# Serialise the constant-building instructions on the Pool queue in the fused attention and FFN kernel

A Trainium2 kernel in raw Bass for eight cores, reviewed for correctness before it was run.

## The reference

~~~python
import numpy as np
import jax
import jax.numpy as jnp
def _softmax(x, axis=-1):
    return jax.nn.softmax(x, axis=axis)
def _gelu(x):
    return jax.nn.gelu(x, approximate=True)
def _silu(x):
    return jax.nn.silu(x)
def _sigmoid(x):
    return jax.nn.sigmoid(x)
def _layernorm(x, axis=-1, eps=1e-5):
    m = jnp.mean(x, axis=axis, keepdims=True)
    v = jnp.var(x, axis=axis, keepdims=True)
    return (x - m) / jnp.sqrt(v + eps)
def _scatter_add(tgt, idx, src, axis=0):
    return tgt.at[idx].add(src)
def _segment_sum(src, seg, n):
    return jax.ops.segment_sum(src, seg, n)
kernel_name = 'mk_prb_d1_jaxref_1024_b75b6d'
def setup_inputs(seed: int = 0):
    np.random.seed(seed)
    _w = jnp.asarray
    def _L0_attn_setup():
        import jax, jax.numpy as jnp
        import numpy as np
        import math
        E = 1024
        H = 16
        D = 32
        DEPTH = 12
        LAMBDA_INIT = 0.8 - 0.6 * math.exp(-0.3 * DEPTH)
        B, T = (4, 1024)
        EPS = 1e-05
        key = jax.random.key(seed)
        ks = jax.random.split(key, 10)
        s = 0.02
        return {'x': jax.random.normal(ks[0], (B, T, E), jnp.float32), 'Wq': jax.random.normal(ks[1], (E, E), jnp.float32) * s, 'Wk': jax.random.normal(ks[2], (E, E), jnp.float32) * s, 'Wv': jax.random.normal(ks[3], (E, E), jnp.float32) * s, 'Wo': jax.random.normal(ks[4], (E, E), jnp.float32) * s, 'lambda_q1': jax.random.normal(ks[5], (D,), jnp.float32) * 0.1, 'lambda_k1': jax.random.normal(ks[6], (D,), jnp.float32) * 0.1, 'lambda_q2': jax.random.normal(ks[7], (D,), jnp.float32) * 0.1, 'lambda_k2': jax.random.normal(ks[8], (D,), jnp.float32) * 0.1, 'g': jnp.ones((2 * D,), jnp.float32)}
    _L0_attn_in = _L0_attn_setup()
    def _L0_ffn_setup():
        import jax, jax.numpy as jnp
        import numpy as np
        D_IN, D_HID = (1024, 4096)
        def _ternary(key, shape):
            return jax.random.randint(key, shape, -1, 2).astype(jnp.float32)
        def _tlin(x, w, s):
            return jnp.einsum('bsi,oi->bso', x, w) * s
        key = jax.random.key(seed)
        ks = jax.random.split(key, 12)
        inv = lambda fan: 1.0 / np.sqrt(fan).astype(np.float32)
        return {'x': jax.random.normal(ks[0], (4, 2048, D_IN), dtype=jnp.float32), 'w1_w': _ternary(ks[1], (D_HID, D_IN)), 'w1_s': jax.random.uniform(ks[2], (D_HID,), dtype=jnp.float32) * inv(D_IN), 'w2_w': _ternary(ks[3], (D_HID, D_IN)), 'w2_s': jax.random.uniform(ks[4], (D_HID,), dtype=jnp.float32) * inv(D_IN), 'h1_w': _ternary(ks[5], (D_HID, D_HID)), 'h1_s': jax.random.uniform(ks[6], (D_HID,), dtype=jnp.float32) * inv(D_HID), 'h2_w': _ternary(ks[7], (D_HID, D_HID)), 'h2_s': jax.random.uniform(ks[8], (D_HID,), dtype=jnp.float32) * inv(D_HID), 'w3_w': _ternary(ks[9], (D_IN, D_HID)), 'w3_s': jax.random.uniform(ks[10], (D_IN,), dtype=jnp.float32) * inv(D_HID)}
    _L0_ffn_in = _L0_ffn_setup()
    _d = {
        "L0_attn_x": _L0_attn_in["x"],
        "L0_attn_Wq": _L0_attn_in["Wq"],
        "L0_attn_Wk": _L0_attn_in["Wk"],
        "L0_attn_Wv": _L0_attn_in["Wv"],
        "L0_attn_Wo": _L0_attn_in["Wo"],
        "L0_attn_lambda_q1": _L0_attn_in["lambda_q1"],
        "L0_attn_lambda_k1": _L0_attn_in["lambda_k1"],
        "L0_attn_lambda_q2": _L0_attn_in["lambda_q2"],
        "L0_attn_lambda_k2": _L0_attn_in["lambda_k2"],
        "L0_attn_g": _L0_attn_in["g"],
        "L0_ffn_w1_w": _L0_ffn_in["w1_w"],
        "L0_ffn_w1_s": _L0_ffn_in["w1_s"],
        "L0_ffn_w2_w": _L0_ffn_in["w2_w"],
        "L0_ffn_w2_s": _L0_ffn_in["w2_s"],
        "L0_ffn_h1_w": _L0_ffn_in["h1_w"],
        "L0_ffn_h1_s": _L0_ffn_in["h1_s"],
        "L0_ffn_h2_w": _L0_ffn_in["h2_w"],
        "L0_ffn_h2_s": _L0_ffn_in["h2_s"],
        "L0_ffn_w3_w": _L0_ffn_in["w3_w"],
        "L0_ffn_w3_s": _L0_ffn_in["w3_s"],
    }
    _x0 = _d["L0_attn_x"]
    _d["L0_attn_x"] = jax.random.normal(jax.random.fold_in(jax.random.key(seed), 1), (4, 4096, 1024), dtype=_x0.dtype)
    del _x0
    return _d
def reference(L0_attn_x, L0_attn_Wq, L0_attn_Wk, L0_attn_Wv, L0_attn_Wo, L0_attn_lambda_q1, L0_attn_lambda_k1, L0_attn_lambda_q2, L0_attn_lambda_k2, L0_attn_g, L0_ffn_w1_w, L0_ffn_w1_s, L0_ffn_w2_w, L0_ffn_w2_s, L0_ffn_h1_w, L0_ffn_h1_s, L0_ffn_h2_w, L0_ffn_h2_s, L0_ffn_w3_w, L0_ffn_w3_s):
    def _L0_attn_ref(x, Wq, Wk, Wv, Wo, lambda_q1, lambda_k1, lambda_q2, lambda_k2, g):
        import jax, jax.numpy as jnp
        import numpy as np
        import math
        E = 1024
        H = 16
        D = 32
        DEPTH = 12
        LAMBDA_INIT = 0.8 - 0.6 * math.exp(-0.3 * DEPTH)
        B, T = (4, 1024)
        EPS = 1e-05
        b, t, _ = x.shape
        scaling = D ** (-0.5)
        q = (x @ Wq.T).reshape(b, t, 2 * H, D).transpose(0, 2, 1, 3) * scaling
        k = (x @ Wk.T).reshape(b, t, 2 * H, D).transpose(0, 2, 1, 3)
        v = (x @ Wv.T).reshape(b, t, H, 2 * D).transpose(0, 2, 1, 3)
        aw = jnp.einsum('bhqd,bhkd->bhqk', q, k)
        aw = jnp.nan_to_num(aw)
        aw = jax.nn.softmax(aw.astype(jnp.float32), axis=-1).astype(q.dtype)
        lam1 = jnp.exp(jnp.sum(lambda_q1 * lambda_k1))
        lam2 = jnp.exp(jnp.sum(lambda_q2 * lambda_k2))
        lam = lam1 - lam2 + LAMBDA_INIT
        aw = aw.reshape(b, H, 2, t, t)
        aw = aw[:, :, 0] - lam * aw[:, :, 1]
        attn = jnp.einsum('bhqk,bhkd->bhqd', aw, v)
        attn = attn * jax.lax.rsqrt(jnp.mean(attn * attn, axis=-1, keepdims=True) + EPS) * g
        attn = attn * (1.0 - LAMBDA_INIT)
        attn = attn.transpose(0, 2, 1, 3).reshape(b, t, H * 2 * D)
        return attn @ Wo.T
    def _L0_ffn_ref(x, w1_w, w1_s, w2_w, w2_s, h1_w, h1_s, h2_w, h2_s, w3_w, w3_s):
        import jax, jax.numpy as jnp
        import numpy as np
        D_IN, D_HID = (1024, 4096)
        def _ternary(key, shape):
            return jax.random.randint(key, shape, -1, 2).astype(jnp.float32)
        def _tlin(x, w, s):
            return jnp.einsum('bsi,oi->bso', x, w) * s
        h = jax.nn.silu(_tlin(x, w1_w, w1_s)) * _tlin(x, w2_w, w2_s)
        h = jax.nn.gelu(_tlin(h, h1_w, h1_s), approximate=False)
        h = jax.nn.gelu(_tlin(h, h2_w, h2_s), approximate=False)
        return _tlin(h, w3_w, w3_s)
    x = L0_attn_x
    xn = _layernorm(x, axis=-1)
    x = x + _L0_attn_ref(xn, L0_attn_Wq, L0_attn_Wk, L0_attn_Wv, L0_attn_Wo, L0_attn_lambda_q1, L0_attn_lambda_k1, L0_attn_lambda_q2, L0_attn_lambda_k2, L0_attn_g) + _L0_ffn_ref(xn, L0_ffn_w1_w, L0_ffn_w1_s, L0_ffn_w2_w, L0_ffn_w2_s, L0_ffn_h1_w, L0_ffn_h1_s, L0_ffn_h2_w, L0_ffn_h2_s, L0_ffn_w3_w, L0_ffn_w3_s)
    return x
~~~

## The kernel before

This version failed with a data race:

~~~text
RaceCondition: Serialization hazard (Pool instruction with Q7 core 0 writing SBUF partitions 64-79 then Pool instruction with Q7 core 4 writing SBUF partitions 64-79): the earlier instruction is Pool instruction #15 and engine Pool is only synchronized with Pool instructions through #13 when the current instruction issues; two Q7 cores both reading, or both writing, the same 16 SBUF partitions at the same time can corrupt data and hang the Pool engine (seen on trn2 hardware). Make the Pool engine wait for the earlier instruction's completion before it issues the current one.
Earlier instruction:
I-34647 :  PL Memset out=[dt.bfloat16@band_set+10273:[[160, 64], [1, 1]]] mode=Const constant=16256  update:S[s_pool]++1
Current instruction:
I-34648 :  PL Memset out=[dt.bfloat16@halves_set:[[128, 128], [1, 128]]] mode=Const constant=0  update:S[s_pool]++1
~~~

~~~python
import math
import contextlib
import numpy as np
import concourse.bass as bass
import concourse.mybir as mybir
from concourse.bass_utils import run_bass_kernel_spmd
F32 = mybir.dt.float32
BF16 = mybir.dt.bfloat16
AF = mybir.ActivationFunctionType
OP = mybir.AluOpType
AX = mybir.AxisListType.X
SEQ, OWN, DM = 4096, 2048, 1024
NG = 8
NQC = 4
NKT = 32
QT = 512
LAMBDA_INIT = 0.8 - 0.6 * math.exp(-0.3 * 12)
ONE_M_LI = 1.0 - LAMBDA_INIT
QK_SCALE = 32.0 ** -0.25
EPS = 1e-5
Z_SHIFT = 40
TAIL_FILL = 110
GELU_BATCH = 4
GELU_BOOST = 12
class Sem:
    __slots__ = ("h", "n")
    def __init__(self, h):
        self.h = h
        self.n = 0
class Lane:
    def __init__(self, name, sem):
        self.name = name
        self.sem = sem
        self.q = []
        self.passed = {}
    def _waits(self, after):
        out = []
        for tok in after:
            if tok is None:
                continue
            s, v = tok
            if v <= 0 or self.passed.get(id(s), 0) >= v:
                continue
            self.passed[id(s)] = v
            out.append((s, v))
        return out
    def op(self, fn, after=(), mark=True):
        waits = self._waits(after)
        if mark:
            self.sem.n += 1
        self.q.append((waits, fn, (self.sem, 1) if mark else None))
        return (self.sem, self.sem.n) if mark else None
    def dma(self, fn, sem, after=()):
        waits = self._waits(after)
        sem.n += 16
        self.q.append((waits, fn, (sem, 16)))
        return (sem, sem.n)
    def hold(self, after):
        waits = self._waits(after)
        if waits:
            self.q.append((waits, None, None))
    def body(self):
        def run(eng):
            for waits, fn, inc in self.q:
                for s, v in waits:
                    eng.wait_ge(s.h, v)
                if fn is None:
                    continue
                ins = fn(eng)
                if inc is not None:
                    ins.then_inc(inc[0].h, inc[1])
        return run
class Ring:
    def __init__(self, aps, sems=None):
        self.aps = aps
        self.sems = sems
        self.free = [() for _ in aps]
        self.i = -1
    def take(self):
        self.i = (self.i + 1) % len(self.aps)
        return self.i, self.aps[self.i], self.free[self.i]
def build():
    nc = bass.Bass("TRN2", target_bir_lowering=False)
    D = nc.dram_tensor
    x_d = D("x", [SEQ, DM], F32, kind="ExternalInput").ap()
    wq_d = D("wqm", [128, 8192], F32, kind="ExternalInput").ap()
    wk_d = D("wkm", [2, 128, 4096], F32, kind="ExternalInput").ap()
    wv_d = D("wvm", [2, 128, 4096], F32, kind="ExternalInput").ap()
    wo_d = D("wom", [2, 128, 4096], F32, kind="ExternalInput").ap()
    w12_d = D("w12m", [16, 128, 4096], F32, kind="ExternalInput").ap()
    h1_d = D("h1m", [32, 128, 4096], F32, kind="ExternalInput").ap()
    h2_d = D("h2m", [32, 128, 4096], F32, kind="ExternalInput").ap()
    w3_d = D("w3m", [8, 128, 4096], F32, kind="ExternalInput").ap()
    sc_d = D("scales", [128, 128], F32, kind="ExternalInput").ap()
    w3s_d = D("w3sb", [128, 1024], F32, kind="ExternalInput").ap()
    g_d = D("g128", [128, 1], F32, kind="ExternalInput").ap()
    lv_d = D("lamvec", [128, 128], F32, kind="ExternalInput").ap()
    out_d = D("out", [OWN, DM], F32, kind="ExternalOutput").ap()
    k_s = D("k_scr", [8, 128, 4096], BF16, kind="Internal").ap()
    v_s = D("v_scr", [8, 128, 4096], BF16, kind="Internal").ap()
    q_s = D("q_scr", [8, 128, 2048], BF16, kind="Internal").ap()
    a_s = D("a_scr", [3, 128, 16384], BF16, kind="Internal").ap()
    f_s = D("f_scr", [OWN, DM], F32, kind="Internal").ap()
    stack = contextlib.ExitStack()
    def sem(n):
        return Sem(stack.enter_context(nc.semaphore(n)))
    def sems(n, k):
        return [sem(f"{n}{i}") for i in range(k)]
    pe = Lane("tensor", sem("s_pe"))
    act = Lane("scalar", sem("s_act"))
    dve = Lane("vector", sem("s_dve"))
    pool = Lane("gpsimd", sem("s_pool"))
    sp = Lane("sync", sem("s_sp"))
    def A(n, s, d):
        return nc.alloc_sbuf_tensor(n, s, d).ap()
    identb = A("identb", [128, 128], BF16)
    band = A("band", [128, 160], BF16)
    halves = A("halves", [128, 128], BF16)
    ones64 = A("ones64", [128, 64], BF16)
    ones16 = A("ones16", [16, 128], F32)
    ident16 = A("ident16", [16, 16], F32)
    diag16 = A("diag16", [16, 16], F32)
    epsb = A("epsb", [128, 1], F32)
    zshb = A("zshb", [128, 1], F32)
    scl = A("scl", [128, 128], F32)
    s1s, s2s, h1s, h2s = (scl[:, 32 * i:32 * (i + 1)] for i in range(4))
    g128 = A("g128s", [128, 1], F32)
    g128s = A("g128sc", [128, 1], F32)
    lvs = A("lvs", [128, 128], F32)
    lmt = A("lmt", [128, 72], F32)
    lamb = A("lamb", [128, 1], F32)
    biasb = A("biasb", [128, 16], F32)
    kmx = A("kmx", [16, 8], F32)
    qmx = A("qmx", [16, 4], F32)
    mx2 = A("mx2", [16, 4], F32)
    kbuf = [A(f"kb{i}", [128, 2048], BF16) for i in range(2)]
    vbuf = [A(f"vb{i}", [128, 2048], BF16) for i in range(2)]
    qbuf = [A(f"qb{i}", [128, 512], BF16) for i in range(2)]
    wbuf = [A(f"wb{i}", [128, 4096], BF16) for i in range(5)]
    bufX = A("bufX", [128, 16384], BF16)
    wring = Ring(wbuf, sems("s_w", 5))
    def fetch_w(src):
        i, ap, free = wring.take()
        tok = pool.dma(lambda e, d=ap, s=src: e.dma_start(d, s), wring.sems[i], free)
        wring.free[i] = ()
        return i, ap, tok
    def drop_w(i, tok):
        wring.free[i] = (tok,)
    s_c = sems("s_c", 4)
    m = []
    m.append(pool.op(lambda e: e.memset(identb, 0.0)))
    t_id = pool.op(lambda e: e.affine_select(
        out=identb, in_=identb, compare_op=OP.not_equal, fill=1.0, base=0,
        pattern=[[-1, 128]], channel_multiplier=1), m)
    t_epsb = pool.op(lambda e: e.memset(epsb, EPS))
    wv = [fetch_w(wv_d[0]), fetch_w(wv_d[1])]
    wk = [fetch_w(wk_d[0]), fetch_w(wk_d[1])]
    s_wq = sem("s_wq")
    t_wq = pool.dma(lambda e: e.dma_start(bufX[:, 0:8192], wq_d), s_wq)
    t_m = pool.op(lambda e: e.memset(band, 0.0))
    pool.op(lambda e: e.memset(band[0:64, 32:33], 1.0), [t_m])
    t_band = pool.op(lambda e: e.memset(band[64:128, 33:34], 1.0), [t_m])
    t_m = pool.op(lambda e: e.memset(halves, 0.0))
    pool.op(lambda e: e.memset(halves[0:64, 0:64], 1.0), [t_m])
    pool.op(lambda e: e.memset(halves[64:128, 64:128], 1.0), [t_m])
    pool.op(lambda e: e.memset(ones64, 1.0))
    pool.op(lambda e: e.memset(ones16, 1.0))
    pool.op(lambda e: e.memset(zshb, Z_SHIFT * math.log(2.0)))
    t_m = pool.op(lambda e: e.memset(ident16, 0.0))
    t_const = pool.op(lambda e: e.affine_select(
        out=ident16, in_=ident16, compare_op=OP.not_equal, fill=1.0, base=0,
        pattern=[[-1, 16]], channel_multiplier=1), [t_m])
    t_scl = pool.dma(lambda e: e.dma_start(scl, sc_d), s_c[0])
    t_g = pool.dma(lambda e: e.dma_start(g128, g_d), s_c[1])
    t_lv = pool.dma(lambda e: e.dma_start(lvs, lv_d), s_c[2])
    top = contextlib.ExitStack()
    xn_own = top.enter_context(nc.sbuf_tensor("xn_own", [128, 16384], BF16)).ap()
    ph1 = contextlib.ExitStack()
    def S1(n, s, d):
        return ph1.enter_context(nc.sbuf_tensor(n, s, d)).ap()
    xoth = [S1(f"xoth{i}", [128, 4096], BF16) for i in range(2)]
    xt = Ring([S1(f"xt{i}", [128, 1024], F32) for i in range(4)], sems("s_xt", 4))
    xnb = Ring([S1(f"xnb{i}", [128, 1024], BF16) for i in range(3)])
    stg = Ring([S1(f"stg{i}", [128, 4096], BF16) for i in range(3)], sems("s_stg", 3))
    sqb = Ring([S1(f"sqb{i}", [128, 512], BF16) for i in range(4)])
    lnst = Ring([S1(f"lnst{i}", [128, 18], F32) for i in range(4)])
    pstat = [ph1.enter_context(nc.psum_tensor(f"pstat{i}", [128, 512], F32)).ap()
             for i in range(2)]
    ptr = Ring([ph1.enter_context(nc.psum_tensor(f"ptr{i}", [128, 512], F32)).ap().bitcast(BF16)
                for i in range(2)])
    ppj = Ring([ph1.enter_context(nc.psum_tensor(f"ppj{i}", [128, 512], F32)).ap()
                for i in range(4)])
    def own_blk(b):
        return xn_own[:, 4096 * b:4096 * (b + 1)]
    blk_tok = [[None] * 4 for _ in range(8)]
    oth_free = [(), ()]
    tiles = {}
    def ln_a(j):
        i, xap, free = xt.take()
        t_x = sp.dma(lambda e: e.dma_start(xap, x_d[128 * j:128 * (j + 1), :]), xt.sems[i], free)
        _, st, stfree = lnst.take()
        t0 = dve.op(lambda e: e.bn_stats(st[:, 0:6], xap[:, 0:512]), [t_x, *stfree])
        t1 = dve.op(lambda e: e.bn_stats(st[:, 6:12], xap[:, 512:1024]))
        t2 = dve.op(lambda e: e.bn_aggr(st[:, 12:14], st[:, 0:12]), [t1])
        t3 = act.op(lambda e: e.activation(st[:, 14:15], st[:, 13:14], AF.Ln, bias=epsb,
                                           scale=1.0), [t2, t_epsb])
        t4 = act.op(lambda e: e.activation(st[:, 15:16], st[:, 14:15], AF.Exp, scale=-0.5), [t3])
        tiles[j] = (i, xap, lnst.i, st, t4)
    def ln_b(j):
        i, xap, si, st, t_rs = tiles.pop(j)
        b, tt = divmod(j, 4)
        _, nb, nfree = xnb.take()
        t_n = dve.op(lambda e: e.tensor_scalar(nb, xap, st[:, 12:13], st[:, 15:16],
                                               OP.subtract, OP.mult), [t_rs, *nfree])
        xt.free[i] = (t_n,)
        lnst.free[si] = (t_n,)
        pi, pt, pfree = ptr.take()
        for c in range(8):
            t_t = pe.op(lambda e, c=c: e.transpose(pt[:, 128 * c:128 * (c + 1)],
                                                   nb[:, 128 * c:128 * (c + 1)], identb),
                        [t_n, t_id, *pfree] if c == 0 else (), mark=(c == 7))
        xnb.free[xnb.i] = (t_t,)
        dst = own_blk(b) if b < 4 else xoth[b % 2]
        wfree = oth_free[b % 2] if b >= 4 else ()
        t_e = act.op(lambda e: e.activation(
            dst.rearrange("p (c t) -> p c t", c=8)[:, :, 128 * tt:128 * (tt + 1)],
            pt.rearrange("p (c t) -> p c t", c=8), AF.Copy), [t_t, *wfree])
        ptr.free[pi] = (t_e,)
        blk_tok[b][tt] = t_e
    def ln_steps():
        for j in range(32):
            if j == 0:
                ln_a(0)
            if j + 1 < 32:
                ln_a(j + 1)
            ln_b(j)
            yield
    lns = ln_steps()
    stores = []
    stat_free = [(), ()]
    w_last = {}
    def proj_block(b):
        blk = (own_blk(b) if b < 4 else xoth[b % 2]).rearrange("p (c t) -> p c t", c=8)
        groups = []
        v_groups = [("v", tt, dh) for tt in range(4) for dh in range(2)]
        k_groups = [("k", g, 0) for g in range(8)]
        q_groups = [("q", g, 0) for g in range(8)] if b < 4 else []
        groups = v_groups + k_groups + q_groups if b == 0 else k_groups + q_groups + v_groups
        every = len(groups) // 4
        st_tiles = {}
        late = []
        def stage(kind):
            if kind not in st_tiles:
                i, ap, free = stg.take()
                st_tiles[kind] = (i, ap, free)
            return st_tiles[kind]
        def emit_stat(kind, g, sq_i, t_sq):
            p = pstat[0] if kind == "k" else pstat[1]
            sf = stat_free[0 if kind == "k" else 1]
            t = pe.op(lambda e: e.matmul(p, band[:, 32 - 2 * g:160 - 2 * g], sqb.aps[sq_i],
                                         start=(g == 0), stop=(g == 7)),
                      [t_sq, t_band, *(sf if g == 0 else ())])
            sqb.free[sq_i] = (t,)
            if g == 7:
                dst = kmx[:, b:b + 1] if kind == "k" else qmx[:, b:b + 1]
                t_r = dve.op(lambda e: e.reduce_max(dst, p[0:16, :], axis=AX), [t])
                stat_free[0 if kind == "k" else 1] = (t_r,)
                w_last["mx"] = t_r
        for n, (kind, a, dh) in enumerate(groups):
            pi, pp, pfree = ppj.take()
            toks = blk_tok[b] if kind != "v" else [blk_tok[b][a]]
            wt = {"k": [wk[0][2], wk[1][2]], "v": [wv[0][2], wv[1][2]], "q": [t_wq]}[kind]
            for ic in range(8):
                if kind == "v":
                    lhs = blk[:, ic, 128 * a:128 * (a + 1)]
                    o = 1024 * (ic % 4) + 512 * dh
                    rhs = wv[ic // 4][1][:, o:o + 512]
                else:
                    o = 1024 * (ic % 4) + 128 * a
                    lhs = (wk[ic // 4][1][:, o:o + 128] if kind == "k"
                           else bufX[:, 1024 * ic + 128 * a:1024 * ic + 128 * (a + 1)])
                    rhs = blk[:, ic, :]
                t_mm = pe.op(lambda e, lhs=lhs, rhs=rhs, ic=ic, pp=pp: e.matmul(
                    pp, lhs, rhs, start=(ic == 0), stop=(ic == 7)),
                    [*toks, *wt, *pfree] if ic == 0 else (), mark=(ic == 7))
            w_last[kind] = t_mm
            si, sap, sfree = stage(kind)
            if kind == "v":
                dst = sap.rearrange("p (g t d) -> p g t d", g=8, t=4)[:, 4 * dh:4 * dh + 4, a, :]
                t_e = dve.op(lambda e, dst=dst, pp=pp: e.tensor_copy(
                    dst, pp.rearrange("p (g d) -> p g d", g=4)), [t_mm, *sfree])
                ppj.free[pi] = (t_e,)
            else:
                dst = sap[:, 512 * a:512 * (a + 1)]
                t_e = act.op(lambda e, dst=dst, pp=pp: e.activation(dst, pp, AF.Copy,
                                                                    scale=QK_SCALE),
                             [t_mm, *sfree])
                ppj.free[pi] = (t_e,)
                _, sq, sqfree = sqb.take()
                t_sq = dve.op(lambda e, sq=sq, dst=dst: e.tensor_mul(sq, dst, dst),
                              [t_e, *sqfree])
                late.append((kind, a, sqb.i, t_sq))
            last_of = {"k": 7, "q": 7}.get(kind)
            if (kind == "v" and a == 3 and dh == 1) or a == last_of:
                if kind == "v":
                    t_s = sp.dma(lambda e, sap=sap: e.dma_start(
                        v_s[:, :, 512 * b:512 * (b + 1)].rearrange("g p t -> p g t"),
                        sap.rearrange("p (g t) -> p g t", g=8)), stg.sems[si], [t_e])
                else:
                    dd = k_s if kind == "k" else q_s
                    t_s = sp.dma(lambda e, sap=sap, dd=dd: e.dma_start(
                        dd[:, :, 512 * b:512 * (b + 1)].rearrange("g p t -> p g t"),
                        sap.rearrange("p (g t) -> p g t", g=8)), stg.sems[si], [t_e])
                stg.free[si] = (t_s,)
                stores.append(t_s)
            if len(late) > 2:
                emit_stat(*late.pop(0))
            if n % every == every - 1:
                next(lns, None)
        for x in late:
            emit_stat(*x)
        if b >= 4:
            oth_free[b % 2] = (w_last["k"], w_last["v"])
    for _ in range(4):
        next(lns)
    for b in range(8):
        proj_block(b)
    for kind, ws in (("v", wv), ("k", wk)):
        for w in ws:
            drop_w(w[0], w_last[kind])
    t = dve.op(lambda e: e.reduce_max(mx2[:, 0:1], kmx, axis=AX), [w_last["mx"]])
    t = dve.op(lambda e: e.reduce_max(mx2[:, 1:2], qmx, axis=AX))
    t = dve.op(lambda e: e.tensor_add(mx2[:, 2:3], mx2[:, 0:1], mx2[:, 1:2]), [t])
    t = dve.op(lambda e: e.tensor_single_scalar(mx2[:, 3:4], mx2[:, 2:3], -0.5, OP.mult), [t])
    t = dve.op(lambda e: e.tensor_scalar(diag16, ident16, mx2[:, 3:4], None, OP.mult),
               [t, t_const])
    pb = pstat[0][:, 0:16]
    t = pe.op(lambda e: e.matmul(pb, ones16, diag16, start=True, stop=True),
              [t, *stat_free[0]])
    t_bias = dve.op(lambda e: e.tensor_copy(biasb, pb), [t])
    t = dve.op(lambda e: e.tensor_mul(lmt[:, 0:32], lvs[:, 0:32], lvs[:, 32:64]), [t_lv])
    t2 = dve.op(lambda e: e.tensor_mul(lmt[:, 32:64], lvs[:, 64:96], lvs[:, 96:128]))
    t = dve.op(lambda e: e.reduce_sum(lmt[:, 64:65], lmt[:, 0:32], axis=AX), [t2])
    t = dve.op(lambda e: e.reduce_sum(lmt[:, 65:66], lmt[:, 32:64], axis=AX))
    t = act.op(lambda e: e.activation(lmt[:, 66:68], lmt[:, 64:66], AF.Exp), [t])
    t = dve.op(lambda e: e.tensor_sub(lmt[:, 68:69], lmt[:, 66:67], lmt[:, 67:68]), [t])
    t_lam = dve.op(lambda e: e.tensor_single_scalar(lamb, lmt[:, 68:69], LAMBDA_INIT, OP.add),
                   [t])
    t_gs = act.op(lambda e: e.activation(g128s, g128, AF.Copy, scale=ONE_M_LI), [t_g])
    ppj_last = [x for f in ppj.free for x in f]
    ptr_last = [x for f in ptr.free for x in f]
    ph1.close()
    ph2 = contextlib.ExitStack()
    t0b = [ph2.enter_context(nc.sbuf_tensor(f"t0b{i}", [128, 1024], F32)).ap() for i in range(2)]
    astg = Ring([ph2.enter_context(nc.sbuf_tensor(f"astg{i}", [128, 1536], BF16)).ap()
                 for i in range(3)], sems("s_as", 3))
    pM = [ph2.enter_context(nc.psum_tensor(f"pM{i}", [128, 1024], F32)).ap() for i in range(4)]
    pM_free = [(t_bias, *stat_free[1]), tuple(ptr_last), tuple(ppj_last), tuple(ppj_last)]
    t0_free = [tuple(stores), tuple(stores)]
    a_tok = [None] * 32
    a_stores = []
    s_k, s_v, s_q = sems("s_k", 2), sems("s_v", 2), sems("s_q", 2)
    units = [(qc, g) for qc in range(NQC) for g in range(NG)]
    k_free, v_free, q_free = [(), ()], [(), ()], [(), ()]
    k_tok, v_tok, q_tok = {}, {}, {}
    def load_k(n):
        u, hf = divmod(n, 2)
        if u >= len(units):
            return
        g = units[u][1]
        k_tok[n] = sp.dma(lambda e: e.dma_start(kbuf[n % 2], k_s[g][:, 2048 * hf:2048 * (hf + 1)]),
                          s_k[n % 2], [*stores, *k_free[n % 2]])
    def load_v(n):
        u, hf = divmod(n, 2)
        if u >= len(units):
            return
        g = units[u][1]
        v_tok[n] = sp.dma(lambda e: e.dma_start(vbuf[n % 2], v_s[g][:, 2048 * hf:2048 * (hf + 1)]),
                          s_v[n % 2], [*stores, *v_free[n % 2]])
    def load_q(u):
        if u >= len(units):
            return
        qc, g = units[u]
        q_tok[u] = sp.dma(lambda e: e.dma_start(qbuf[u % 2], q_s[g][:, QT * qc:QT * (qc + 1)]),
                          s_q[u % 2], [*stores, *q_free[u % 2]])
    load_q(0)
    load_k(0)
    load_v(0)
    load_k(1)
    load_v(1)
    load_q(1)
    w12 = None
    for ot in range(32):
        if ot % 2 == 0:
            w12 = fetch_w(w12_d[ot // 2])
        wo_ = 2048 * (ot % 2)
        wap, t_w = w12[1], w12[2]
        ai, ast, afree = astg.take()
        for hf in range(2):
            pu, pw = pM[2 * hf], pM[2 * hf + 1]
            for which, pp in ((0, pu), (1, pw)):
                for ic in range(8):
                    lhs = wap[:, wo_ + 1024 * which + 128 * ic:wo_ + 1024 * which + 128 * (ic + 1)]
                    for cc in range(2):
                        rhs = xn_own[:, 4096 * (2 * hf + cc) + 512 * ic:
                                     4096 * (2 * hf + cc) + 512 * (ic + 1)]
                        first = ic == 0 and cc == 0
                        last = ic == 7 and cc == 1
                        tk = pe.op(lambda e, pp=pp, lhs=lhs, rhs=rhs, ic=ic, cc=cc: e.matmul(
                            pp[:, 512 * cc:512 * (cc + 1)], lhs, rhs,
                            start=(ic == 0), stop=(ic == 7)),
                            [t_w, *pM_free[2 * hf + which]] if first else (), mark=last)
                if which == 0:
                    t_u = tk
            t_si = act.op(lambda e, pu=pu, hf=hf, ot=ot: e.activation(
                t0b[hf], pu, AF.Silu, scale=s1s[:, ot:ot + 1]), [t_u, t_scl, *t0_free[hf]])
            pM_free[2 * hf] = (t_si,)
            if hf == 0:
                dve.op(lambda e, pw=pw, ot=ot: e.scalar_tensor_tensor(
                    bufX[:, 512 * ot:512 * (ot + 1)], pw[:, 0:512], s2s[:, ot:ot + 1],
                    t0b[0][:, 0:512], OP.mult, OP.mult), [t_si, tk, t_scl, w_last["q"]])
                t_v = dve.op(lambda e, pw=pw, ot=ot, ast=ast: e.scalar_tensor_tensor(
                    ast[:, 0:512], pw[:, 512:1024], s2s[:, ot:ot + 1],
                    t0b[0][:, 512:1024], OP.mult, OP.mult), afree)
                a_tok[ot] = t_v
            else:
                t_v = dve.op(lambda e, pw=pw, ot=ot, ast=ast: e.scalar_tensor_tensor(
                    ast[:, 512:1536], pw, s2s[:, ot:ot + 1],
                    t0b[1], OP.mult, OP.mult), [t_si, tk])
            t0_free[hf] = (t_v,)
            pM_free[2 * hf + 1] = (t_v,)
        if ot % 2 == 1:
            drop_w(w12[0], tk)
        t_as = sp.dma(lambda e, ast=ast, ot=ot: e.dma_start(
            a_s[:, :, 512 * ot:512 * (ot + 1)].rearrange("c p t -> p c t"),
            ast.rearrange("p (c t) -> p c t", c=3)), astg.sems[ai], [t_v])
        astg.free[ai] = (t_as,)
        a_stores.append(t_as)
    t_w12 = tk
    ph2.close()
    top.close()
    ph3 = contextlib.ExitStack()
    def S3(n, s, d):
        return ph3.enter_context(nc.sbuf_tensor(n, s, d)).ap()
    bufY = S3("bufY", [128, 16384], BF16)
    cat = S3("cat", [128, NG * QT], BF16)
    gst = Ring([S3(f"gst{i}", [128, GELU_BATCH * 512], F32) for i in range(2)])
    eb = [S3(f"e{i}", [128, 2048], BF16) for i in range(3)]
    acc = S3("acc", [128, 2048], F32)
    accb = S3("accb", [128, 2048], BF16)
    sA = S3("sA", [128, 512], F32)
    sB = S3("sB", [128, 512], F32)
    rA = S3("rA", [128, 512], F32)
    rB = S3("rB", [128, 512], F32)
    csq = S3("csq", [128, 512], BF16)
    w3sb = S3("w3bc", [128, 1024], F32)
    xo = Ring([S3(f"xo{i}", [128, 512], F32) for i in range(2)], sems("s_xo", 2))
    ft = Ring([S3(f"ft{i}", [128, 512], F32) for i in range(2)], sems("s_ft", 2))
    s_x = sem("s_bx")
    psS = ph3.enter_context(nc.psum_tensor("psS", [128, 2048], F32)).ap()
    psA = ph3.enter_context(nc.psum_tensor("psA", [128, 512], F32)).ap()
    psB = ph3.enter_context(nc.psum_tensor("psB", [128, 512], F32)).ap()
    psF = [ph3.enter_context(nc.psum_tensor(f"psF{i}", [128, 512], F32)).ap() for i in range(2)]
    p2_done = [t_w12, *pM_free[0], *pM_free[1], *pM_free[2], *pM_free[3], *a_stores]
    act.hold(p2_done)
    dve.hold(p2_done)
    sp.hold(p2_done)
    t_w3s = sp.dma(lambda e: e.dma_start(w3sb, w3s_d), s_c[3])
    f_free = [tuple(pM_free[3]), tuple(pM_free[3])]
    fstate = {"cur": 1, "n": 0, "len": 0}
    def f_take(length):
        fstate["cur"] ^= 1
        fstate["n"] = 0
        fstate["len"] = length
        return fstate["cur"]
    cat_tok = {}
    wo_due = []
    boost = [0]
    f_store = {}
    def h_stage(src_d, src, dst, ssc, src_tok):
        dst_tok = [None] * 32
        held = []
        for ot in range(32):
            wi, wap, t_w = fetch_w(src_d[ot])
            b = f_take(32)
            pf = psF[b]
            for ic in range(32):
                tk = pe.op(lambda e, pf=pf, wap=wap, ic=ic: e.matmul(
                    pf, wap[:, 128 * ic:128 * (ic + 1)], src[:, 512 * ic:512 * (ic + 1)],
                    start=(ic == 0), stop=(ic == 31)),
                    [src_tok[ic], *((t_w, *f_free[b]) if ic == 0 else ())], mark=(ic == 31))
                fstate["n"] += 1
                if ic < 31:
                    yield
            drop_w(wi, tk)
            if ot % GELU_BATCH == 0:
                gi, gap, gfree = gst.take()
            o = 512 * (ot % GELU_BATCH)
            t_e = dve.op(lambda e, gap=gap, o=o, pf=pf, ot=ot: e.tensor_scalar(
                gap[:, o:o + 512], pf, ssc[:, ot:ot + 1], None, OP.mult), [tk, *gfree])
            f_free[b] = (t_e,)
            if ot % GELU_BATCH == GELU_BATCH - 1:
                o0 = 512 * (ot + 1 - GELU_BATCH)
                t_g_ = act.op(lambda e, gap=gap, o0=o0: e.activation(
                    dst[:, o0:o0 + 512 * GELU_BATCH], gap, AF.Gelu), [t_e])
                gst.free[gi] = (t_g_,)
                for k in range(GELU_BATCH):
                    dst_tok[ot - k] = t_g_
                boost[0] = GELU_BOOST
            yield
            if ot % 4 == 3:
                yield from wo_maybe()
        last_pe[0] = tk
        return dst_tok
    last_pe = [None]
    def w3_stage(c, src, src_tok):
        for dh in range(2):
            ws = [fetch_w(w3_d[4 * dh + s]) for s in range(4)]
            for tt in range(4):
                r0 = 512 * c + 128 * tt
                xi, xap, xfree = xo.take()
                t_x = sp.dma(lambda e, xap=xap, r0=r0, dh=dh: e.dma_start(
                    xap, x_d[r0:r0 + 128, 512 * dh:512 * (dh + 1)]), xo.sems[xi], xfree)
                b = f_take(32)
                pf = psF[b]
                for ic in range(32):
                    wsl = ws[ic // 8]
                    lastw = ic % 8 == 7 and (tt == 3 or ic == 31)
                    tk = pe.op(lambda e, pf=pf, wsl=wsl, ic=ic, tt=tt: e.matmul(
                        pf, src[:, 512 * ic + 128 * tt:512 * ic + 128 * (tt + 1)],
                        wsl[1][:, 512 * (ic % 8):512 * (ic % 8 + 1)],
                        start=(ic == 0), stop=(ic == 31)),
                        [src_tok[ic], wsl[2], *(f_free[b] if ic == 0 else ())], mark=lastw)
                    if lastw and tt == 3:
                        drop_w(wsl[0], tk)
                    fstate["n"] += 1
                    if ic < 31:
                        yield
                ti, tap, tfree = ft.take()
                t_a = dve.op(lambda e, tap=tap, pf=pf, dh=dh: e.tensor_mul(
                    tap, pf, w3sb[:, 512 * dh:512 * (dh + 1)]), [tk, t_w3s, *tfree])
                f_free[b] = (t_a,)
                t_b = dve.op(lambda e, tap=tap, xap=xap: e.tensor_add(tap, tap, xap), [t_a, t_x])
                xo.free[xi] = (t_b,)
                t_s = sp.dma(lambda e, tap=tap, r0=r0, dh=dh: e.dma_start(
                    f_s[r0:r0 + 128, 512 * dh:512 * (dh + 1)], tap), ft.sems[ti], [t_b])
                ft.free[ti] = (t_s,)
                f_store[(c, tt, dh)] = t_s
                yield
                yield from wo_maybe()
        last_pe[0] = tk
    out_toks = []
    def wo_stage(c):
        for dh in range(2):
            wi, wap, t_w = fetch_w(wo_d[dh])
            for tt in range(4):
                r0 = 512 * c + 128 * tt
                xi, xap, xfree = xo.take()
                t_x = sp.dma(lambda e, xap=xap, r0=r0, dh=dh: e.dma_start(
                    xap, f_s[r0:r0 + 128, 512 * dh:512 * (dh + 1)]), xo.sems[xi],
                    [*xfree, f_store[(c, tt, dh)]])
                b = f_take(8)
                pf = psF[b]
                for g in range(NG):
                    tk = pe.op(lambda e, pf=pf, wap=wap, g=g, tt=tt: e.matmul(
                        pf, cat[:, QT * g + 128 * tt:QT * g + 128 * (tt + 1)],
                        wap[:, 512 * g:512 * (g + 1)], start=(g == 0), stop=(g == 7)),
                        [cat_tok[(c, g)], *((t_w, *f_free[b]) if g == 0 else ())],
                        mark=(g == 7))
                    fstate["n"] += 1
                    if g < 7:
                        yield
                ti, tap, tfree = ft.take()
                t_o = dve.op(lambda e, tap=tap, pf=pf, xap=xap: e.tensor_add(tap, pf, xap),
                             [tk, t_x, *tfree])
                f_free[b] = (t_o,)
                xo.free[xi] = (t_o,)
                t_s = sp.dma(lambda e, tap=tap, r0=r0, dh=dh: e.dma_start(
                    out_d[r0:r0 + 128, 512 * dh:512 * (dh + 1)], tap), ft.sems[ti], [t_o])
                ft.free[ti] = (t_s,)
                out_toks.append(t_s)
                yield
            drop_w(wi, tk)
        cat_free[0] = tk
    cat_free = [None]
    def wo_maybe():
        while wo_due and (wo_due[0], 3, 1) in f_store:
            yield from wo_stage(wo_due.pop(0))
    def ffn():
        a, b = bufX, bufY
        a1_tok = a_tok
        for c in range(NQC):
            a2_tok = yield from h_stage(h1_d, a, b, h1s, a1_tok)
            a3_tok = yield from h_stage(h2_d, b, a, h2s, a2_tok)
            if c + 1 < NQC:
                t_ld = sp.dma(lambda e, b=b, c=c: e.dma_start(b, a_s[c]), s_x, [last_pe[0]])
                a1_tok = [t_ld] * 32
            yield from w3_stage(c, a, a3_tok)
            a, b = b, a
        yield from wo_maybe()
    filler = ffn()
    def pump(n):
        for k in range(n):
            if next(filler, "end") == "end":
                return k
        return n
    steps = [(u, kt) for u in range(len(units)) for kt in range(NKT)]
    e_free = [(), (), ()]
    s_tok, x_tok, add_tok = {}, {}, {}
    av_free = [tuple(pM_free[2])]
    acc_prev = [None]
    accb_free = [()]
    def emit_s(i):
        u, kt = steps[i]
        n = 2 * u + kt // 16
        kb, qb = kbuf[n % 2], qbuf[u % 2]
        o = 128 * (kt % 16)
        after = [k_tok[n], q_tok[u]]
        after += [x_tok[i - 1]] if i else [*pM_free[0], *pM_free[1]]
        for h in range(4):
            tk = pe.op(lambda e, h=h: e.matmul(
                psS[:, 512 * h:512 * (h + 1)], kb[32 * h:32 * (h + 1), o:o + 128],
                qb[32 * h:32 * (h + 1), :], start=True, stop=True,
                tile_position=(32 * h, 0)), after if h == 0 else (), mark=(h == 3))
        s_tok[i] = tk
        if kt % 16 == 15:
            k_free[n % 2] = (tk,)
            load_k(n + 2)
        if kt == 31:
            q_free[u % 2] = (tk,)
            load_q(u + 2)
    def emit_exp(i):
        u, kt = steps[i]
        g = units[u][1]
        ee = eb[i % 3]
        for p in range(2):
            tk = act.op(lambda e, p=p: e.activation(
                ee[:, 1024 * p:1024 * (p + 1)], psS[:, 1024 * p:1024 * (p + 1)], AF.Exp,
                bias=biasb[:, 2 * g + p:2 * g + p + 1]),
                [s_tok[i], t_bias, *e_free[i % 3]] if p == 0 else ())
        x_tok[i] = tk
    def emit_av(i):
        u, kt = steps[i]
        n = 2 * u + kt // 16
        vb = vbuf[n % 2]
        o = 128 * (kt % 16)
        ee = eb[i % 3]
        after = [x_tok[i], v_tok[n], *(av_free[0] if kt == 0 else ())]
        for j, (dst, h, lo) in enumerate(((psA, 0, 0), (psA, 2, 64), (psB, 1, 0), (psB, 3, 64))):
            tk = pe.op(lambda e, dst=dst, h=h, lo=lo: e.matmul(
                dst[lo:lo + 64, :], vb[:, o + lo:o + lo + 64], ee[:, 512 * h:512 * (h + 1)],
                start=(kt == 0), stop=(kt == 31), tile_position=(0, lo)),
                after if j == 0 else (), mark=(j == 3))
        if kt % 16 == 15:
            v_free[n % 2] = (tk,)
            load_v(n + 2)
        return tk
    def emit_add(i):
        kt = steps[i][1]
        ee = eb[i % 3]
        if kt == 0:
            return None
        if kt == 1:
            tk = dve.op(lambda e: e.tensor_add(acc, eb[(i - 1) % 3], ee), [x_tok[i]])
            add_tok[i - 1] = tk
        elif kt == NKT - 1:
            tk = dve.op(lambda e: e.tensor_add(accb, acc, ee),
                        [x_tok[i], acc_prev[0], *accb_free[0]])
        else:
            tk = dve.op(lambda e: e.tensor_add(acc, acc, ee), [x_tok[i], acc_prev[0]])
        acc_prev[0] = tk
        add_tok[i] = tk
        return tk
    pending = []
    def aux_bank():
        return fstate["cur"] ^ 1
    def finish(u, t_av, t_acc, t_evA, t_evB):
        qc, g = units[u]
        st = {}
        def z(which):
            b = aux_bank()
            pf = psF[b]
            for j, (h, lo) in enumerate(((which, 0), (2 + which, 64))):
                tk = pe.op(lambda e, h=h, lo=lo: e.matmul(
                    pf[lo:lo + 64, :], ones64, accb[:, 512 * h:512 * (h + 1)],
                    start=True, stop=True, tile_position=(0, lo)),
                    [t_acc, t_const, *f_free[b]] if j == 0 else (), mark=(j == 1))
            r = rA if which == 0 else rB
            t1 = act.op(lambda e: e.activation(r, pf, AF.Ln, scale=2.0 ** Z_SHIFT),
                        [tk, st.get("free")])
            f_free[b] = (t1,)
            t2 = act.op(lambda e: e.activation(r, r, AF.Exp, bias=zshb, scale=-1.0), [t1])
            if which == 0:
                st["n0"] = dve.op(lambda e: e.tensor_mul(sA, sA, rA), [t2, t_evA])
            else:
                accb_free[0] = (tk,)
                t3 = dve.op(lambda e: e.scalar_tensor_tensor(
                    sB, sB, lamb, rB, OP.mult, OP.mult), [t2, t_evB, t_lam])
                t4 = dve.op(lambda e: e.tensor_sub(sA, sA, sB), [t3, st["n0"]])
                st["sq"] = act.op(lambda e: e.activation(csq, sA, AF.Square), [t4])
        def ms():
            b = aux_bank()
            pf = psF[b]
            tk = pe.op(lambda e: e.matmul(pf, halves, csq, start=True, stop=True),
                       [st["sq"], *f_free[b]])
            t1 = act.op(lambda e: e.activation(rA, pf, AF.Ln, bias=epsb, scale=1.0 / 64), [tk])
            f_free[b] = (t1,)
            t2 = act.op(lambda e: e.activation(rB, rA, AF.Exp, scale=-0.5), [t1])
            cat_tok[(qc, g)] = dve.op(lambda e: e.scalar_tensor_tensor(
                cat[:, QT * g:QT * (g + 1)], sA, g128s, rB, OP.mult, OP.mult),
                [t2, t_gs, cat_free[0]])
            if g == NG - 1:
                wo_due.append(qc)
        pending.extend([lambda: z(0), lambda: z(1), ms])
    n_fill = NQC * (1024 + 1024 + 256) + (NQC - 1) * 64
    rate = (n_fill - TAIL_FILL) / len(steps)
    done = 0.0
    emitted = 0
    emit_s(0)
    emit_exp(0)
    for i, (u, kt) in enumerate(steps):
        if i + 1 < len(steps):
            if i >= 2:
                e_free[(i + 1) % 3] = (av_done, add_tok.get(i - 2))
            emit_s(i + 1)
        t_av = emit_av(i)
        av_done = t_av
        if i + 1 < len(steps):
            emit_exp(i + 1)
        if kt == NKT - 1:
            t_evA = dve.op(lambda e: e.tensor_copy(sA, psA), [t_av])
            t_evB = dve.op(lambda e: e.tensor_copy(sB, psB), [t_av])
            av_free[0] = (t_evB,)
        t_add = emit_add(i)
        if kt == NKT - 1:
            finish(u, t_av, t_add, t_evA, t_evB)
        done += rate
        want = int(done) - emitted
        if boost[0] and want > 0:
            want = want + boost[0]
            boost[0] = 0
        elif want > 0:
            want = max(0, want - 1) if emitted > done - 40 else want
        quota = want
        while quota > 0:
            if pending and fstate["len"] == 32 and 8 <= fstate["n"] <= 26:
                pending.pop(0)()
                pending_gap = min(quota, 6)
                got = pump(pending_gap)
            else:
                got = pump(1)
            quota -= max(got, 1)
            emitted += got
    while pending:
        if fstate["n"] < fstate["len"] - 1:
            pending.pop(0)()
        pump(16)
    while pump(1):
        pass
    sp.hold(out_toks)
    with nc.Block() as block:
        block.sync(sp.body())
        block.tensor(pe.body())
        block.scalar(act.body())
        block.vector(dve.body())
        block.gpsimd(pool.body())
    ph3.close()
    stack.close()
    return nc
def host_layout(inputs):
    def W(a):
        return np.ascontiguousarray(np.asarray(a), dtype=np.float32)
    def f(n):
        return np.asarray(inputs["L0_" + n])
    o = {}
    o["wqm"] = W(f("attn_Wq").T.reshape(8, 128, 1024).transpose(1, 0, 2).reshape(128, 8192))
    for n in ("k", "v"):
        o[f"w{n}m"] = W(f("attn_W" + n).T.reshape(2, 4, 128, 1024).transpose(0, 2, 1, 3)
                        .reshape(2, 128, 4096))
    o["wom"] = W(f("attn_Wo").T.reshape(8, 128, 2, 512).transpose(2, 1, 0, 3)
                 .reshape(2, 128, 4096))
    w1 = f("ffn_w1_w").reshape(32, 128, 8, 128).transpose(0, 3, 2, 1).reshape(32, 128, 1024)
    w2 = f("ffn_w2_w").reshape(32, 128, 8, 128).transpose(0, 3, 2, 1).reshape(32, 128, 1024)
    o["w12m"] = W(np.concatenate([w1, w2], axis=2).reshape(16, 2, 128, 2048)
                  .transpose(0, 2, 1, 3).reshape(16, 128, 4096))
    o["h1m"] = W(f("ffn_h1_w").reshape(32, 128, 32, 128).transpose(0, 3, 2, 1)
                 .reshape(32, 128, 4096))
    o["h2m"] = W(f("ffn_h2_w").reshape(32, 128, 32, 128).transpose(0, 3, 2, 1)
                 .reshape(32, 128, 4096))
    o["w3m"] = W(f("ffn_w3_w").T.reshape(4, 8, 128, 2, 512).transpose(3, 0, 2, 1, 4)
                 .reshape(8, 128, 4096))
    o["scales"] = W(np.concatenate([f("ffn_" + n).reshape(32, 128).T
                                    for n in ("w1_s", "w2_s", "h1_s", "h2_s")], axis=1))
    o["w3sb"] = W(np.tile(f("ffn_w3_s").reshape(1, 1024), (128, 1)))
    g = f("attn_g")
    o["g128"] = W(np.concatenate([g, g]).reshape(128, 1))
    o["lamvec"] = W(np.tile(np.concatenate([f("attn_lambda_q1"), f("attn_lambda_k1"),
                                            f("attn_lambda_q2"), f("attn_lambda_k2")])
                            .reshape(1, 128), (128, 1)))
    return o
def kernel(**inputs):
    shared = host_layout(inputs)
    x = np.ascontiguousarray(np.asarray(inputs["L0_attn_x"]), dtype=np.float32)
    nc = build()
    in_maps = []
    for c in range(8):
        b, h = c // 2, c % 2
        xb = x[b]
        xc = np.ascontiguousarray(np.concatenate(
            [xb[h * OWN:(h + 1) * OWN], xb[(1 - h) * OWN:(2 - h) * OWN]]))
        m = dict(shared)
        m["x"] = xc
        in_maps.append(m)
    res = run_bass_kernel_spmd(nc, in_maps, core_ids=list(range(8)))
    out = np.empty((4, SEQ, DM), dtype=np.float32)
    for c in range(8):
        b, h = c // 2, c % 2
        out[b, h * OWN:(h + 1) * OWN] = res.results[c]["out"]
    return out
~~~

## The change

The previous version stopped on a Pool serialization hazard: a memset starting at partition 64 runs on Q7 cores 0–3, and the following 128-partition memset reaches the same partitions from cores 4–7 with nothing between them. The new `fill` helper issues every constant memset and `affine_select` on the Pool lane with a wait on the completion of the one before. Tokens that later engines need (`t_id`, `t_epsb`, `t_band`, `t_const`) are taken from the same chain. The rest of the kernel is unchanged.

~~~diff
--- before.py
+++ after.py
@@ -146,31 +146,34 @@
         return i, ap, tok
     def drop_w(i, tok):
         wring.free[i] = (tok,)
     s_c = sems("s_c", 4)
-    m = []
-    m.append(pool.op(lambda e: e.memset(identb, 0.0)))
-    t_id = pool.op(lambda e: e.affine_select(
+    chain = [None]
+    def fill(fn):
+        chain[0] = pool.op(fn, [chain[0]])
+        return chain[0]
+    fill(lambda e: e.memset(identb, 0.0))
+    t_id = fill(lambda e: e.affine_select(
         out=identb, in_=identb, compare_op=OP.not_equal, fill=1.0, base=0,
-        pattern=[[-1, 128]], channel_multiplier=1), m)
-    t_epsb = pool.op(lambda e: e.memset(epsb, EPS))
+        pattern=[[-1, 128]], channel_multiplier=1))
+    t_epsb = fill(lambda e: e.memset(epsb, EPS))
     wv = [fetch_w(wv_d[0]), fetch_w(wv_d[1])]
     wk = [fetch_w(wk_d[0]), fetch_w(wk_d[1])]
     s_wq = sem("s_wq")
     t_wq = pool.dma(lambda e: e.dma_start(bufX[:, 0:8192], wq_d), s_wq)
-    t_m = pool.op(lambda e: e.memset(band, 0.0))
-    pool.op(lambda e: e.memset(band[0:64, 32:33], 1.0), [t_m])
-    t_band = pool.op(lambda e: e.memset(band[64:128, 33:34], 1.0), [t_m])
-    t_m = pool.op(lambda e: e.memset(halves, 0.0))
-    pool.op(lambda e: e.memset(halves[0:64, 0:64], 1.0), [t_m])
-    pool.op(lambda e: e.memset(halves[64:128, 64:128], 1.0), [t_m])
-    pool.op(lambda e: e.memset(ones64, 1.0))
-    pool.op(lambda e: e.memset(ones16, 1.0))
-    pool.op(lambda e: e.memset(zshb, Z_SHIFT * math.log(2.0)))
-    t_m = pool.op(lambda e: e.memset(ident16, 0.0))
-    t_const = pool.op(lambda e: e.affine_select(
+    fill(lambda e: e.memset(band, 0.0))
+    fill(lambda e: e.memset(band[0:64, 32:33], 1.0))
+    t_band = fill(lambda e: e.memset(band[64:128, 33:34], 1.0))
+    fill(lambda e: e.memset(halves, 0.0))
+    fill(lambda e: e.memset(halves[0:64, 0:64], 1.0))
+    fill(lambda e: e.memset(halves[64:128, 64:128], 1.0))
+    fill(lambda e: e.memset(ones64, 1.0))
+    fill(lambda e: e.memset(ones16, 1.0))
+    fill(lambda e: e.memset(zshb, Z_SHIFT * math.log(2.0)))
+    fill(lambda e: e.memset(ident16, 0.0))
+    t_const = fill(lambda e: e.affine_select(
         out=ident16, in_=ident16, compare_op=OP.not_equal, fill=1.0, base=0,
-        pattern=[[-1, 16]], channel_multiplier=1), [t_m])
+        pattern=[[-1, 16]], channel_multiplier=1))
     t_scl = pool.dma(lambda e: e.dma_start(scl, sc_d), s_c[0])
     t_g = pool.dma(lambda e: e.dma_start(g128, g_d), s_c[1])
     t_lv = pool.dma(lambda e: e.dma_start(lvs, lv_d), s_c[2])
     top = contextlib.ExitStack()
~~~

## The check

The check is the build for the chip, then a run in the instruction-level simulator with its race detector on. The run must end, and the outputs must be finite and agree with the reference within bounds. The ways it can end:

A. it passes
B. a data race: two accesses to the same memory (SBUF, PSUM or DRAM) that nothing orders, a PSUM bank conflict among them
C. a semaphore race: a wait that different increments can meet, or an increment or clear that is not ordered with a wait and can change what the wait sees
D. deadlock or hang: instructions wait on each other for ever, whether the build finds the cycle, the simulator stops, or the run times out
E. NaN or inf turns up in an output or on the way
F. wrong values: finite, but they differ from the reference by more than the check allows
G. a read of memory that was never written or still holds another tile's data, or an access out of bounds
H. the build refuses the kernel: no space, an operand or instruction that the hardware rules do not allow, or a check of the builder such as low-precision accumulation
I. the chip stops the program with an error

## The review, before the run

**Pool chain.** `chain[0] = pool.op(fn, [chain[0]])` passes the previous `(s_pool, n)` token. The first call passes `[None]`, which `_waits` skips. Each later call waits for s_pool ≥ n before it issues and then adds one.

`passed` only skips values already waited for, and the values rise by one, so no link is dropped. The weight DMAs between `epsb` and `band` use their own semaphores and do not disturb the count. The reported pair, `band[64:128, 33:34]` then `halves`, is now separated. So are `halves[64:128, 64:128]` then `ones64`, and the 16-partition fills. After `t_const` the Pool lane carries only DMAs, and a DMA following a memset was not flagged before.

**Consumers of constants.** The stat matmul waits on `t_band`, which now implies all three band writes. `diag16` waits on `t_const`, and PE reaches `ones16` through that DVE token. `ones64` is covered by `t_const` in `z`; `halves` and `zshb` follow transitively.

**Deadlock.** Every wait names a token emitted earlier, and each lane replays in emission order. Emission order is therefore a valid schedule. The chain waits only on earlier Pool work.

**Weight ring, 5 slots.** `take()` returns `()` for a slot still held, so an early refill would go unguarded. `w3_stage` holds four slots, and `wo_stage` takes a fifth and then a sixth.
- This is safe only if wo never starts while w3 still holds slots.
- At about 9.08 filler steps per attention step, wo(0) runs near filler 2432 inside `h_stage`. wo(1) runs at 4672 or 4800. wo(2) runs at 7040 and wo(3) at 9408.
- All of these fall in `h_stage` after a drop, or after tt = 3, dh = 1, when all four slots are dropped.

**`cat` reuse.** The next query chunk's first `ms` must be emitted after wo has set `cat_free`. For chunk 0 that is about 2615 against 2496; for chunk 1, 4939 against 4864 at worst; for chunk 2, 7264 against 7104. The margin is smallest at chunk 1, about 75 filler steps. This schedule-dependent place deserves the least trust, and the change does not touch it.

**Tail.** `TAIL_FILL` leaves about 110 filler steps. The last `z(0)`, `z(1)` and `ms` need at most about 80, so `wo_due` holds 3 before the final `wo_maybe`.

**PSUM.** `pM0`–`pM3` cover the banks of pstat, ptr and ppj, and `pM_free` carries their last readers. `psS` waits for `x_tok[i - 1]`, and its four row tiles use four banks. The two `psA` groups sit on partitions 0–63 and 64–127, so their start flags clear different quadrants. `aux_bank()` is the bank not in use, guarded by `f_free`.

**SBUF reuse across phases.** In phase 2, ACT waits on `t_u` and on all `stores` before writing `t0b`, and DVE follows through `t_si`. In phase 3, `hold(p2_done)` on ACT, DVE and SP covers the last PE matmul and `a_stores`.

**Attention buffers.** `e_free[(i + 1) % 3]` carries AV(i−1) and add(i−2), and the kt = 0 add token is filled in at kt = 1. `rA`, `rB`, `csq` and `accb` are ordered through ACT, PE and DVE tokens. The `stg` reads by `tensor_mul` precede reuse because PE waits on `t_sq` before the later matmuls that ACT waits for. The remaining unguarded same-engine cases, such as `acc` across units, are write-after-read on in-order DVE.

**DMA semaphores.** There is one per slot, `s_x` apart, and each transfer is observed before the next on the same semaphore issues. No wait can be met by a later transfer.

**Numerics and layouts.** The bias bound −0.5(kmax² + qmax²) is around −8, so the exponentials neither overflow nor vanish. The denominator is near 1. The accumulators are fp32 and ternary weights are exact in bf16. Host layouts match the slices. The 1e-5 eps is included in both norms, and Gelu is the exact form.

**Build.** The preceding version already reached the simulator, and this change adds only waits. The residual risk is that the failed run ended near the start, so the later phases have not been shown to run clean.

Chances: A 84%, B 6%, C 1%, D 2%, E 1%, F 3%, G 1%, H 1%, I 1%.

Forecast: A

## The result

The version failed with a data race.

~~~text
RaceCondition: Single-core race (core 0)
WRITE(acc) without proper synchronization with prior op READ(acc) which is DVE instruction #878, but this WRITE is only synchronized with DVE instructions through #877.
Prior Instruction I-31774 : DVE TensorTensor out=[dt.bfloat16@accb_set:[[2048, 128], [1, 2048]]] in=[dt.float32@acc_set:[[2048, 128], [1, 2048]], dt.bfloat16@e1_set:[[2048, 128], [1, 2048]]] op=AluOpType.add  update:S[s_dve]++1
Current Instruction I-31778 : DVE TensorTensor out=[dt.float32@acc_set:[[2048, 128], [1, 2048]]] in=[dt.bfloat16@e2_set:[[2048, 128], [1, 2048]], dt.bfloat16@e0_set:[[2048, 128], [1, 2048]]] op=AluOpType.add  update:S[s_dve]++1
~~~

## The repair

A later version passed the same check. Against the failing version:

~~~diff
--- before.py
+++ after.py
@@ -664,7 +664,8 @@
         if kt == 0:
             return None
         if kt == 1:
-            tk = dve.op(lambda e: e.tensor_add(acc, eb[(i - 1) % 3], ee), [x_tok[i]])
+            tk = dve.op(lambda e: e.tensor_add(acc, eb[(i - 1) % 3], ee),
+                        [x_tok[i], acc_prev[0]])
             add_tok[i - 1] = tk
         elif kt == NKT - 1:
             tk = dve.op(lambda e: e.tensor_add(accb, acc, ee),
~~~

## Why

**The fault.** `acc` is one float32 buffer shared by all 32 attention units. At the end of a unit, `emit_add` reads it in `e.tensor_add(accb, acc, ee)`. The next unit first overwrites it at kt = 1:

`tk = dve.op(lambda e: e.tensor_add(acc, eb[(i - 1) % 3], ee), [x_tok[i]])`

The only wait here is on ACT's exponential. Every other add carries `acc_prev[0]`; this one does not. The pair is a write after a read on the same engine, and the checker wants a completion wait even there.

**Where it was caught.** Counting DVE operations in emission order:
- Phase 1 issues 300, the bias and lambda set-up 12, and phase 2 96, which makes 408.
- Units 0–8 issue 37 each (31 adds, two evacuations, four in `finish`), which makes 333.
- Unit 9 up to its `accb` add issues 33.
- The filler has by then issued 80 for chunk 0, 16 for chunk 1's first h stage and 8 in `wo_stage`, which makes 104.

The sum is 878, so #878 is unit 9's `accb` add at i = 319. Its operand is `eb[319 % 3]`, the `e1` of the message. The flagged write is at i = 321, reading `eb[2]` and `eb[0]`, also as printed.

**Why through #877.** `t_evA` and `t_evB` are emitted just before the `accb` add, so #877 is `t_evB`. The next unit's first AV matmul waits on it through `av_free[0] = (t_evB,)`. A filler matmul group ends after that AV on PE, and its `tensor_scalar` (#879) waits on the group's token, so DVE learns of #877. The token `x_tok[321]` reaches back only to the add at i = 318, through `e_free`.

**Why not at every boundary.** One indirect route can carry #878 back to DVE. The matmul in `z(0)` waits on `t_acc`, ACT's Ln and Exp follow it, and the DVE multiply of `sA` waits on the Exp.

If `z(0)` is emitted before the next unit's kt = 1 add, the overwrite is ordered by accident. Inside the step loop `z(0)` is popped only when `8 <= fstate["n"] <= 26`:
- At i = 317 the filler crosses step 2880, where `boost[0]` is set.
- At i = 318 it pumps 22 steps, to 2908, so `n` is 28.
- At i = 319 `want` is −3 and nothing is pumped.
- At i = 320 five steps run. `n` goes through 28 to 32 and on to 1, so the window is never open.

`z(0)` therefore comes after the write, and nothing orders the pair.

**The repair.** It adds `acc_prev[0]` to the kt = 1 add. After the first unit this is the previous unit's `accb` add, so DVE waits for that read to complete whatever the filler does. In unit 0 it is `None`, which `_waits` skips. The awaited operation is earlier in the same lane, so the wait cannot deadlock. This is a real ordering edge, not a way to quiet the check, and the repaired version passed. The reflow of the call over two lines has no effect.

**Relation to the change.** The `fill` chain did its own job, since the Pool hazard is no longer the error reported. It has nothing to do with this race: the kt = 1 line was already there, and the earlier run reported the Pool error instead.

**Not settled.** No run shows which later unit boundaries would also have been flagged.

## On a chip

Harm at this spot is doubtful and no run shows any. The Trainium skill's VectorE page says a drain after each operation is no data-visibility fence, but what it measures on one engine is stale read-after-write, which one intervening DVE operation removed; it measures no write-after-read like this one, where by the count above #879 also lies between.

## The review in hindsight

The review had the exact buffer in hand and let it go: "The remaining unguarded same-engine cases, such as `acc` across units, are write-after-read on in-order DVE." It assumed that queue order on one engine satisfies the race detector. The code gave a hint: the kt ≥ 2 adds and the `accb` add, which also read what the previous add wrote, all carry `acc_prev[0]` although they too are DVE after DVE, and only the kt = 1 write omits it.

Looking for another path would have led to `z(0)` as the first carrier of `t_acc` back to DVE. The review computed filler positions for the weight ring and for `cat`. The same arithmetic on the 8-to-26 window shows that `z(0)` can slip past kt = 1.

Its reading of the Pool chain was right, as was its residual warning that the earlier run had stopped near the start. It named `cat` reuse as least trusted, and the repaired version passed with that code unchanged.

## What to carry to other kernels

In hand-synchronised code, treat a write after a read on the same engine as a dependency that needs a completion wait, and give the first write to a reused accumulator the token of its last reader in the previous round. If such a pair is ordered only through other engines, check that the route is emitted before the overwrite at every boundary, above all when a pacing heuristic decides when its pieces are emitted. A repair that clears an error raised early in a run says nothing of the code after that point, so reread every same-engine reuse there too.
